# A change to a kernel

A Trainium2 kernel in Tile for eight cores. Each change is traced through the code before it is run; then its result is given, and at the end why.

## The inputs

From the reference program:

~~~python
kernel_name = 'mk_adaln_d1_jaxref_r4_ea7bb2'
~~~

The reference program's inputs, by name, type and shape, before any split over the cores:

~~~text
L0_attn_X: bfloat16 [2, 2048, 1024]
L0_attn_Wq: bfloat16 [1024, 1024]
L0_attn_Wk: bfloat16 [1024, 256]
L0_attn_Wv: bfloat16 [1024, 256]
L0_attn_Wo: bfloat16 [1024, 1024]
L0_ffn_W: bfloat16 [1024, 1024]
L0_ffn_b: bfloat16 [1024]
L0_ffn_A: bfloat16 [64, 1024]
L0_ffn_B: bfloat16 [1024, 64]
L0_ffn_gate_w: bfloat16 [4, 1024]
L0_ffn_gate_b: bfloat16 [4]
L0_c: bfloat16 [2, 1024]
L0_wmod: bfloat16 [1024, 6144]
~~~

## The kernel

This version passes the check below.

~~~python
import numpy as np
import ml_dtypes
from concourse import mybir
import concourse.bass as bass
from concourse.replica_groups import get_dma_mask_from_physical
from concourse.libnrt import logical_to_physical_core_id, CoreAddress
F32 = mybir.dt.float32
F16 = mybir.dt.float16
BF = mybir.dt.bfloat16
AF = mybir.ActivationFunctionType
ALU = mybir.AluOpType
AX = mybir.AxisListType
ET = mybir.EngineType
GROUP = [list(range(8))]
SCALE = float(1.0 / np.sqrt(np.float32(32.0)))
SHIFT = 60.0
NKM = 64
GAP = -1
BUDGET = 590
def input_shard_spec():
    return {}
def _tables():
    half = 16
    inv = 1.0 / (10000.0 ** (np.arange(half, dtype=np.float64) / half))
    pos = np.arange(2048, dtype=np.float64)
    ang = pos[:, None] * inv[None, :]
    cos, sin = np.cos(ang), np.sin(ang)
    kt = np.concatenate([cos, -sin, sin], axis=1).reshape(16, 128, 48).astype(np.float32)
    m = np.arange(128) % 16
    qc = cos[:, m].reshape(16, 128, 128).transpose(0, 2, 1)
    qs = sin[:, m].reshape(16, 128, 128).transpose(0, 2, 1)
    qt = np.stack([qc, qs], axis=2).astype(np.float16)
    return kt, qt
def _consts():
    ident = np.eye(128)
    rot = np.zeros((128, 128))
    for blk in range(4):
        for m in range(16):
            rot[blk * 32 + m + 16, blk * 32 + m] = -1.0
            rot[blk * 32 + m, blk * 32 + m + 16] = 1.0
    c16 = np.concatenate([ident, rot], axis=1).astype(np.float16)
    q = np.arange(128)[:, None]
    k = np.arange(NKM)[None, :]
    mask = np.where(k > q, -1e30, 0.0)
    kk, qq = np.arange(128)[:, None], np.arange(128)[None, :]
    tri = np.where(kk > qq, 0.0, 3e38)
    cbf = np.concatenate([ident, mask, tri], axis=1).astype(ml_dtypes.bfloat16)
    return c16, cbf
def kernel(tc, ins, outs):
    nc = tc.nc
    V, G, A, T = nc.vector, nc.gpsimd, nc.scalar, nc.tensor
    X = ins["L0_attn_X"]
    out = outs[0]
    kt_np, qt_np = _tables()
    c16_np, cbf_np = _consts()
    kt_d = nc.inline_tensor(kt_np, "ktab")
    qt_d = nc.inline_tensor(qt_np, "qtab")
    c16_d = nc.inline_tensor(c16_np, "c16")
    cbf_d = nc.inline_tensor(cbf_np, "cbf")
    CH = [(0, 0), (0, 1), (1, 0), (1, 1)]
    with tc.sbuf_pool(name="cst", bufs=1) as cp, tc.sbuf_pool(name="wrk", bufs=2) as wp, \
            tc.psum_pool(name="psS", bufs=2) as psS, tc.psum_pool(name="psO", bufs=1) as psO, \
            tc.psum_pool(name="psW", bufs=3) as psW, tc.manual_schedule():
        def psw(shape, dt, name):
            return psW.tile(shape, dt, name=name, tag="W")
        pid = nc.sync.partition_id()
        c_raw = cp.tile([16, 128], BF, name="c_raw")
        A.dma_start(out=c_raw[:], in_=ins["L0_c"][:, :].rearrange("b (k f) -> (b k) f", f=128))
        c16 = cp.tile([128, 256], F16, name="c16t")
        A.dma_start(out=c16[:], in_=c16_d[:, :])
        xs = {i: cp.tile([128, 1024], BF, name=f"x{i}") for i in range(4)}
        def load_x(i):
            b, hf = CH[i]
            nc.sync.dma_start(out=xs[i][:], in_=X[b, bass.ds(hf * 1024 + pid * 128, 128), :])
        wm = cp.tile([128, 8, 6, 128], BF, name="wm")
        wmv = ins["L0_wmod"][:, :].rearrange("(k p) (s f) -> p k s f", p=128, s=6)
        def load_wm(s):
            nc.sync.dma_start(out=wm[:, :, s, :], in_=wmv[:, :, s, bass.ds(pid * 128, 128)])
        load_wm(0)
        load_wm(1)
        load_x(0)
        Wkv = cp.tile([128, 8, 512], BF, name="Wkv")
        Wq = cp.tile([128, 8, 1024], BF, name="Wq")
        ktab = {hf: cp.tile([128, 48], F32, name=f"ktab{hf}") for hf in range(2)}
        qtab = {hf: cp.tile([128, 2, 128], F16, name=f"qtab{hf}") for hf in range(2)}
        cbf = cp.tile([128, 256 + NKM], BF, name="cbft")
        Wog = cp.tile([128, 8, 1024], F16, name="Wog")
        Wraw = Wog[:].bitcast(BF)
        Wo = cp.tile([128, 8, 1024], BF, name="Wo")
        agr = cp.tile([68, 1024], BF, name="agr")
        Br = cp.tile([128, 8, 64], BF, name="Br")
        BT = cp.tile([65, 1024], BF, name="BT")
        gbrow = cp.tile([1, 68], BF, name="gbrow")
        def load_tab(hf):
            nc.sync.dma_start(out=ktab[hf][:], in_=kt_d[bass.ds(hf * 8 + pid, 1), :, :].rearrange("o p f -> (o p) f"))
            nc.sync.dma_start(out=qtab[hf][:], in_=qt_d[bass.ds(hf * 8 + pid, 1), :, :, :].rearrange("o p c t -> (o p) c t"))
        def load_first():
            G.memset(Wkv[0:1, 0:1, 0:1], 0.0)
            load_tab(0)
            nc.sync.dma_start(out=Wkv[:, :, 0:256], in_=ins["L0_attn_Wk"][:, :].rearrange("(k p) f -> p k f", p=128))
            nc.sync.dma_start(out=Wkv[:, :, 256:512], in_=ins["L0_attn_Wv"][:, :].rearrange("(k p) f -> p k f", p=128))
            wqv = ins["L0_attn_Wq"][:, :].rearrange("(k p) f -> p k f", p=128)
            G.memset(Wq[0:1, 0:1, 0:1], 0.0)
            for h in range(2):
                nc.sync.dma_start(out=Wq[:, :, h * 512:h * 512 + 512], in_=wqv[:, :, h * 512:h * 512 + 512])
            load_x(1)
            nc.sync.dma_start(out=cbf[:], in_=cbf_d[:, :])
            load_tab(1)
        def load_rest():
            def held(t):
                V.memset(t, 0.0)
            for s in (2, 3, 4, 5):
                held(wm[0:1, 0, s, 0:1])
                load_wm(s)
                yield GAP
                yield GAP
            wv_ = ins["L0_ffn_W"][:, :].rearrange("(k p) f -> p k f", p=128)
            wo_ = ins["L0_attn_Wo"][:, :].rearrange("(k p) f -> p k f", p=128)
            for h in range(4):
                held(Wraw[0:1, h * 2, 0:1])
                nc.sync.dma_start(out=Wraw[:, h * 2:h * 2 + 2, :], in_=wv_[:, h * 2:h * 2 + 2, :])
                yield GAP
                yield GAP
            for i in (2, 3):
                held(xs[i][0:1, 0:1])
                load_x(i)
                yield GAP
            held(agr[0:1, 0:1])
            nc.sync.dma_start(out=agr[0:64, :], in_=ins["L0_ffn_A"][:, :])
            nc.sync.dma_start(out=agr[64:68, :], in_=ins["L0_ffn_gate_w"][:, :])
            nc.sync.dma_start(out=Br[:], in_=ins["L0_ffn_B"][:, :].rearrange("(k p) f -> p k f", p=128))
            nc.sync.dma_start(out=BT[64:65, :], in_=ins["L0_ffn_b"][:].unsqueeze(0))
            nc.sync.dma_start(out=gbrow[:, 64:68], in_=ins["L0_ffn_gate_b"][:].unsqueeze(0))
            yield GAP
            for h in range(4):
                held(Wo[0:1, h * 2, 0:1])
                nc.sync.dma_start(out=Wo[:, h * 2:h * 2 + 2, :], in_=wo_[:, h * 2:h * 2 + 2, :])
                yield GAP
                yield GAP
        id16 = c16[:, 0:128]
        rot16 = c16[:, 128:256]
        idbf = cbf[:, 0:128]
        maskbf = cbf[:, 128:128 + NKM]
        tri4 = cbf[:, 128 + NKM:256 + NKM].unsqueeze(1).to_broadcast([128, 4, 128])
        ones16 = cp.tile([128, 128], F16, name="ones16")
        V.memset(ones16[:], 1.0)
        V.memset(gbrow[:], 0.0)
        zw = cp.tile([128, 512], F16, name="zw")
        V.memset(zw[:], 0.0)
        def warm(n):
            p = psw([128, 512], F32, "warm")
            for _ in range(n):
                T.matmul(p[:], lhsT=ones16[:], rhs=zw[:], start=True, stop=True)
        QaB = [cp.tile([128, 2, 2, 512], F16, name=f"Qa{i}") for i in range(3)]
        for t in QaB:
            for p in range(2):
                G.memset(t[32 + 64 * p:64 + 64 * p, :, :, :], 0.0)
        mhalf = cp.tile([128, 1], F32, name="mhalf")
        V.memset(mhalf[:], -0.5)
        fin = Wq
        tmT = cp.tile([65, 128], F16, name="tmT")
        V.memset(tmT[64:65, :], 1.0)
        def coll(dst, src, then=None, **kw):
            with tc.collective(replica_groups=GROUP, shared_outs=[dst], sems=1) as cc:
                (s,) = cc.sems
                n = cc.remote_dma_broadcast_einops(dst, src, remote_sem=s, **kw)
                if then:
                    then()
                cc.wait_inc(s, n, acquire=[dst])
        def ln_stats(srcs, nm):
            st = wp.tile([128, 2, 6], F32, name=f"st{nm}", tag="st")
            for h in range(2):
                V.bn_stats(st[:, h, :], srcs[h])
            mv = wp.tile([128, 2], F32, name=f"mv{nm}", tag="mv")
            V.bn_aggr(mv[:], st[:])
            rs = wp.tile([128, 1], F32, name=f"rs{nm}", tag="rs")
            V.tensor_scalar(rs[:], mv[:, 1:2], 1e-5, None, op0=ALU.add)
            rstd = wp.tile([128, 1], F32, name=f"rstd{nm}", tag="rstd")
            G.tensor_tensor(rstd[:], rs[:], mhalf[:], op=ALU.pow)
            return mv, rstd
        def normed(src, nm):
            mv, rstd = ln_stats([src[:, 0:512], src[:, 512:1024]], nm)
            xn = wp.tile([128, 1024], F16, name=f"xn{nm}", tag="xn")
            V.tensor_scalar(xn[:], src, mv[:, 0:1], rstd[:], op0=ALU.subtract, op1=ALU.mult)
            return xn
        def trans(xn, mod, sh_col, sc_col, nm, act=False):
            pT = psw([128, 8, 128], F16, f"pT{nm}")
            for k in range(8):
                T.transpose(pT[:, k, :], xn[:, k * 128:k * 128 + 128], id16)
            hT = wp.tile([128, 8, 128], F16, name=f"hT{nm}", tag="hT")
            for k in range(8):
                if act and k % 2:
                    A.activation(hT[:, k, :], pT[:, k, :], AF.Identity, bias=mod[:, k, sh_col:sh_col + 1], scale=mod[:, k, sc_col:sc_col + 1])
                else:
                    V.tensor_scalar(hT[:, k, :], pT[:, k, :], mod[:, k, sc_col:sc_col + 1], mod[:, k, sh_col:sh_col + 1],
                                    op0=ALU.mult, op1=ALU.add)
            return hT
        e = cp.tile([16, 128], F32, name="e_c")
        A.activation(e[:], c_raw[:], AF.Exp, scale=-1.0)
        V.tensor_scalar(e[:], e[:], 1.0, None, op0=ALU.add)
        V.reciprocal(e[:], e[:])
        sl = cp.tile([16, 128], F16, name="silu")
        V.tensor_tensor(sl[:], c_raw[:], e[:], op=ALU.mult)
        ps = psw([128, 16], F16, "ps_c")
        T.transpose(ps[:], sl[:], c16[0:16, 0:16])
        csT = cp.tile([128, 2, 8], F16, name="csT")
        V.tensor_copy(csT[:].rearrange("p b k -> p (b k)"), ps[:])
        def mod_mm(secs, name):
            p = psw([128, len(secs), 2], F32, name)
            for n, s in enumerate(secs):
                for k in range(8):
                    T.matmul(p[:, n, :], lhsT=wm[:, k, s, :], rhs=csT[:, :, k], start=(k == 0), stop=(k == 7))
            return p
        warm(3)
        pA = mod_mm((0, 1), "ps_modA")
        mA = cp.tile([128, 2, 2], F32, name="mA")
        V.tensor_copy(mA[:, 0, :], pA[:, 0, :])
        V.tensor_scalar(mA[:, 1, :], pA[:, 1, :], 1.0, None, op0=ALU.add)
        modA = cp.tile([128, 8, 4], F32, name="modA")
        xn0 = normed(xs[0][:], "q0")
        coll(modA[:], mA[:].rearrange("p s b -> p (s b)"), then=load_first, repeat="R p f -> S p R f")
        warm(10)
        modBt = cp.tile([128, 8, 8], F32, name="modB")
        def mod_b():
            pB = mod_mm((2, 3, 4, 5), "ps_modB")
            mB = cp.tile([128, 4, 2], F32, name="mB")
            V.tensor_copy(mB[:, 1, :], pB[:, 1, :])
            V.tensor_scalar(mB[:, 2, :], pB[:, 2, :], 1.0, None, op0=ALU.add)
            g = cp.tile([128, 2, 2], F32, name="g_raw")
            V.tensor_copy(g[:, 0, :], pB[:, 0, :])
            V.tensor_copy(g[:, 1, :], pB[:, 3, :])
            sg = cp.tile([128, 2, 2], F32, name="g_sg")
            V.tensor_scalar(sg[:], g[:], 0.0, 2.0, op0=ALU.is_ge, op1=ALU.mult)
            V.tensor_scalar(sg[:], sg[:], 1.0, None, op0=ALU.subtract)
            V.tensor_tensor(g[:], g[:], sg[:], op=ALU.mult)
            V.tensor_scalar(g[:], g[:], 0.25, None, op0=ALU.max)
            V.tensor_tensor(mB[:, 0, :], g[:, 0, :], sg[:, 0, :], op=ALU.mult)
            V.tensor_tensor(mB[:, 3, :], g[:, 1, :], sg[:, 1, :], op=ALU.mult)
            yield 800
            coll(modBt[:], mB[:].rearrange("p s b -> p (s b)"), repeat="R p f -> S p R f")
            yield GAP
        recv, Qa, Ka = {}, {}, {}
        QC = 225
        def qkv(c, xn=None):
            b, hf = CH[c]
            if xn is None:
                xn = normed(xs[c][:], f"q{c}")
                yield GAP
                yield GAP
            hT = trans(xn, modA, b, 2 + b, f"q{c}", act=c == 0)
            yield 600
            yield GAP
            send = wp.tile([128, 8, QC], F16, name=f"send{c}", tag="send", bufs=1)
            pk = psw([128, 512], F32, f"pkv{c}")
            for k in range(8):
                T.matmul(pk[:], lhsT=hT[:, k, :], rhs=Wkv[:, k, :], start=(k == 0), stop=(k == 7))
                if k % 2:
                    yield 526
            kk = wp.tile([128, 8, 32], F16, name=f"kk{c}", tag="kk", bufs=1)
            V.tensor_copy(kk[:].rearrange("p h d -> p (h d)"), pk[:, 0:256])
            V.tensor_copy(send[:, :, 193:225], pk[:, 256:512].rearrange("p (h d) -> p h d", h=8))
            kr = wp.tile([128, 8, 32], F32, name=f"kr{c}", tag="kr", bufs=1)
            kr2 = wp.tile([128, 8, 32], F32, name=f"kr2{c}", tag="kr2", bufs=1)
            cosb = ktab[hf][:, 0:16].unsqueeze(1).to_broadcast([128, 8, 16])
            nsinb = ktab[hf][:, 16:32].unsqueeze(1).to_broadcast([128, 8, 16])
            sinb = ktab[hf][:, 32:48].unsqueeze(1).to_broadcast([128, 8, 16])
            G.memset(send[:, :, 160:193], 0.0)
            G.memset(send[:, :, 160:193:32], 1.0)
            G.tensor_tensor(kr[:, :, 0:16], kk[:, :, 0:16], cosb, op=ALU.mult)
            G.tensor_tensor(kr[:, :, 16:32], kk[:, :, 16:32], cosb, op=ALU.mult)
            G.tensor_tensor(kr2[:, :, 0:16], kk[:, :, 16:32], nsinb, op=ALU.mult)
            G.tensor_tensor(kr2[:, :, 16:32], kk[:, :, 0:16], sinb, op=ALU.mult)
            G.tensor_tensor(send[:, :, 128:160], kr[:], kr2[:], op=ALU.add)
            cb_ = qtab[hf][:, 0, :].unsqueeze(1).to_broadcast([128, 4, 128])
            sb_ = qtab[hf][:, 1, :].unsqueeze(1).to_broadcast([128, 4, 128])
            def proj(jh):
                pq = psw([128, 4, 128], F32, f"pq{c}{jh}")
                for j in range(4):
                    for k in range(8):
                        T.matmul(pq[:, j, :], lhsT=Wq[:, k, (jh * 4 + j) * 128:(jh * 4 + j) * 128 + 128], rhs=hT[:, k, :],
                                 start=(k == 0), stop=(k == 7))
                    yield 540
                q16 = wp.tile([128, 4, 128], F16, name=f"q16{c}{jh}", tag="q16")
                V.tensor_copy(q16[:], pq[:])
                qa = wp.tile([128, 4, 128], F16, name=f"qa{c}{jh}", tag="qa")
                V.tensor_tensor(qa[:], q16[:], cb_, op=ALU.mult)
                qs.append((q16, qa))
            def rope(jh):
                q16, qa = qs[jh]
                pr = psw([128, 4, 128], F32, f"pr{c}{jh}")
                T.matmul(pr[:].rearrange("p j t -> p (j t)"), lhsT=rot16, rhs=q16[:].rearrange("p j t -> p (j t)"), start=True, stop=True)
                qb = wp.tile([128, 4, 128], F16, name=f"qb{c}{jh}", tag="qb")
                V.tensor_tensor(qb[:], pr[:], sb_, op=ALU.mult)
                V.tensor_tensor(send[:, jh * 4:jh * 4 + 4, 0:128], qa[:], qb[:], op=ALU.add)
            qs = []
            yield from proj(0)
            yield from proj(1)
            rope(0)
            yield 263
            yield GAP
            rope(1)
            yield 263
            recv[c] = cp.tile([128, 8, QC], F16, name=f"recv{c}")
            coll(recv[c][:], send[:], rearrange="R p S f -> S p R f")
            for _ in range(4):
                yield GAP
        def unpack(c):
            b, hf = CH[c]
            r = recv[c]
            if hf == 0:
                Ka[b] = cp.tile([128, 2048], F16, name=f"Ka{b}")
            pk = psw([128, 8, 128], F16, f"pka{c}")
            for q in range(8):
                T.transpose(pk[0:64, q, :], r[:, q, 128:192], id16)
            cols = slice(hf * 1024, hf * 1024 + 1024)
            qa = Qa[c] = QaB[c % 3]
            for g in range(4):
                V.tensor_copy(qa[64 * (g // 2):64 * (g // 2) + 32, :, g % 2, :].rearrange("p u (r t) -> p u r t", r=4),
                              r[32 * g:32 * g + 32, :, 0:128].rearrange("p (u r) t -> p u r t", u=2))
            if c == 0:
                A.activation(Ka[b][0:64, cols], pk[0:64].rearrange("p q t -> p (q t)"), AF.Copy)
            else:
                V.tensor_copy(Ka[b][0:64, cols], pk[0:64].rearrange("p q t -> p (q t)"))
            V.tensor_copy(Ka[b][64:128, cols], Ka[b][0:64, cols])
            yield 600
            yield GAP
            yield GAP
            for hb in range(2):
                mneg = wp.tile([128, 2, 2, 4], F16, name=f"mneg{c}{hb}", tag="mneg")
                pm = [psw([128, 2, 4, NKM], F32, f"pm{c}{hb}{p}") for p in range(2)]
                for qq in range(4):
                    qb = hb * 4 + qq
                    masked = hf == 0 and qb * 128 < NKM
                    for sl_ in range(2):
                        for p in range(2):
                            o = pm[p][:, sl_, qq, :]
                            if masked:
                                T.matmul(o, lhsT=idbf, rhs=maskbf, start=True, stop=False)
                            T.matmul(o, lhsT=qa[64 * p:64 * p + 32, hb, sl_, qq * 128:qq * 128 + 128],
                                     rhs=Ka[b][64 * p:64 * p + 32, 0:NKM], start=not masked, stop=True)
                for p in range(2):
                    V.tensor_reduce(mneg[:, p, :, :], pm[p][:], axis=AX.X, op=ALU.max, negate=True)
                yield 600
                yield GAP
                pt = psw([16, 128], F16, f"pmt{c}{hb}")
                T.transpose(pt[:], mneg[:].rearrange("p a b c -> p (a b c)"), id16)
                mt = wp.tile([16, 128], F16, name=f"mt{c}{hb}", tag="mt")
                V.tensor_scalar(mt[:], pt[:], -SHIFT / SCALE, None, op0=ALU.add)
                for p in range(2):
                    nc.sync.dma_start(out=qa[32 + 64 * p:33 + 64 * p, hb, :, :].rearrange("o s (q t) -> o (s q) t", t=128),
                                      in_=mt[8 * p:8 * p + 8, :])
            for _ in range(3):
                yield GAP
        WT = cp.tile([128, 8, 1024], BF, name="WT")
        Wg = cp.tile([128, 8, 1024], F16, name="Wg")
        AGT = cp.tile([128, 8, 68], BF, name="AGT")
        BTg = cp.tile([65, 1024], F16, name="BTg")
        def prep_weights():
            for k in range(8):
                p = psw([128, 8, 128], BF, f"pw{k}")
                for o in range(8):
                    T.transpose(p[:, o, :], Wraw[:, o, k * 128:k * 128 + 128], idbf)
                A.activation(WT[:, k, :], p[:].rearrange("p o f -> p (o f)"), AF.Copy)
                yield 540
                yield GAP
        def prep_small():
            p = psw([128, 8, 68], BF, "pag")
            for k in range(8):
                T.transpose(p[:, k, :], agr[:, k * 128:k * 128 + 128], cbf[0:68, 0:68])
            V.tensor_copy(AGT[:], p[:])
            yield 300
            yield GAP
            p = psw([64, 1024], BF, "pbt")
            for k in range(8):
                T.transpose(p[:, k * 128:k * 128 + 128], Br[:, k, :], idbf)
            V.tensor_copy(BT[0:64, :], p[:])
            yield 540
            yield GAP
        gbc = {}
        wmf = wm[:].rearrange("p k s f -> p (k s f)").bitcast(F16)
        def gate_bc():
            for n, col in ((0, 0), (1, 6)):
                for b in range(2):
                    dg = wmf[:, 4096 + b * 1024:5120 + b * 1024].rearrange("p (j t) -> p j t", j=8)
                    G.tensor_tensor(dg, id16.unsqueeze(1).to_broadcast([128, 8, 128]),
                                    modBt[:, :, col + b:col + b + 1].to_broadcast([128, 8, 128]), op=ALU.mult)
                    gbc[n, b] = wmf[:, (n * 2 + b) * 1024:(n * 2 + b) * 1024 + 1024]
            for n, col in ((0, 0), (1, 6)):
                for b in range(2):
                    dg = wmf[:, 4096 + b * 1024:5120 + b * 1024].rearrange("p (j t) -> p j t", j=8)
                    G.tensor_tensor(dg, id16.unsqueeze(1).to_broadcast([128, 8, 128]),
                                    modBt[:, :, col + b:col + b + 1].to_broadcast([128, 8, 128]), op=ALU.mult)
                    yield GAP
                    yield GAP
                    gt = gbc[n, b]
                    for h in range(2):
                        p = psw([128, 512], F32, f"pg{n}{b}{h}")
                        T.matmul(p[:], lhsT=ones16[:], rhs=dg[:, h * 4:h * 4 + 4, :].rearrange("p j t -> p (j t)"), start=True, stop=True)
                        V.tensor_copy(gt[:, h * 512:h * 512 + 512], p[:])
                    yield 526
                    yield GAP
        def fold(b):
            for j in range(8):
                G.tensor_tensor(Wog[:, j, :], Wo[:, j, :], gbc[0, b], op=ALU.mult)
                yield GAP
            for j in range(8):
                G.tensor_tensor(Wg[:, j, :], WT[:, j, :], gbc[1, b], op=ALU.mult)
                yield GAP
            G.tensor_tensor(BTg[:], BT[:], gbc[1, b][0:65, :], op=ALU.mult)
            yield GAP
        OTr = {}
        def post(c):
            b, hf = CH[c]
            ot = OTr[c]
            x1 = wp.tile([128, 1024], F32, name=f"x1{c}", tag="x1", bufs=1)
            for h in range(2):
                hs = slice(h * 512, h * 512 + 512)
                p = psw([128, 512], F32, f"px1{c}{h}")
                for j in range(8):
                    T.matmul(p[:], lhsT=ot[:, j, :], rhs=Wog[:, j, hs], start=(j == 0), stop=(j == 7))
                    if j % 2:
                        yield 526
                V.tensor_tensor(x1[:, hs], p[:], xs[c][:, hs], op=ALU.add)
            xn = normed(x1[:], f"p{c}")
            for _ in range(3):
                yield GAP
            hT = trans(xn, modBt, 2 + b, 4 + b, f"p{c}", act=c == 3)
            yield 600
            yield GAP
            yield GAP
            tg = psw([128, 68], F32, f"tg{c}")
            T.matmul(tg[:], lhsT=ones16[0:1, :], rhs=gbrow[:], start=True, stop=False)
            for k in range(8):
                T.matmul(tg[:], lhsT=hT[:, k, :], rhs=AGT[:, k, :], start=False, stop=(k == 7))
            ts = wp.tile([128, 68], F32, name=f"ts{c}", tag="ts")
            V.tensor_copy(ts[:], tg[:])
            yield 320
            L = wp.tile([128, 3], F32, name=f"L{c}", tag="L")
            R_ = wp.tile([128, 3], F32, name=f"R{c}", tag="R")
            s = [ts[:, 64 + q:65 + q] for q in range(4)]
            V.tensor_copy(L[:, 0:1], s[0])
            V.tensor_copy(R_[:, 2:3], s[3])
            V.tensor_tensor(L[:, 1:2], s[0], s[1], op=ALU.max)
            V.tensor_tensor(R_[:, 1:2], s[2], s[3], op=ALU.max)
            V.tensor_tensor(L[:, 2:3], L[:, 1:2], s[2], op=ALU.max)
            V.tensor_tensor(R_[:, 0:1], R_[:, 1:2], s[1], op=ALU.max)
            V.tensor_tensor(L[:], L[:], R_[:], op=ALU.is_lt)
            tm = wp.tile([128, 64], F16, name=f"tm{c}", tag="tm")
            V.tensor_copy(tm[:, 0:8], ts[:, 0:8])
            for n, (a0, a1) in enumerate(((8, 16), (16, 32), (32, 64))):
                V.tensor_scalar(tm[:, a0:a1], ts[:, a0:a1], L[:, n:n + 1], None, op0=ALU.mult)
            ob = wp.tile([128, 1024], BF, name=f"ob{c}", tag="ob", bufs=2)
            for h in range(2):
                hs = slice(h * 512, h * 512 + 512)
                p = psw([128, 512], F32, f"pf{c}{h}")
                for k in range(8):
                    T.matmul(p[:], lhsT=hT[:, k, :], rhs=Wg[:, k, hs], start=(k == 0), stop=False)
                    if k % 2:
                        yield 526
                if h == 0:
                    pt = psw([64, 128], F16, f"ptm{c}")
                    T.transpose(pt[:], tm[:], id16)
                    V.tensor_copy(tmT[0:64, :], pt[:])
                    yield 60
                    yield GAP
                T.matmul(p[:], lhsT=tmT[:], rhs=BTg[:, hs], start=False, stop=True)
                V.tensor_tensor(ob[:, hs], p[:], x1[:, hs], op=ALU.add)
                yield 263
            obs[c] = ob
        obs = {}
        def deliver(c):
            b, hf = CH[c]
            ob = obs[c]
            with tc.collective(replica_groups=GROUP, shared_outs=[fin[:]], sems=1, alternate_barrier_sems=True) as cc:
                (sm,) = cc.sems
                for arm in tc.SwitchCoreId([ET.Pool], n=128):
                    rank = arm.logical % 8
                    tgt = arm.logical - rank
                    def phys(l):
                        return logical_to_physical_core_id(l, arm.node_id_4)
                    ta = CoreAddress.from_physical(phys(tgt))
                    if rank:
                        mask = get_dma_mask_from_physical(int(arm) % 128, phys(tgt))
                        cc.remote_dma(fin[:, rank, :], ob[:], remote_sem=sm, pid=ta.pnc, routing_id=ta.rid, dma_engine_mask=mask)
                    else:
                        cc.wait_entry_barrier(synchronizes=[fin[:]])
                        tot = 0
                        for q in range(1, 8):
                            tot += bin(get_dma_mask_from_physical(phys(tgt + q), phys(tgt))).count("1")
                        cc.wait_inc(sm, tot, acquire=[fin[:]])
            base = hf * 1024
            nc.sync.dma_start(out=out[b, base:base + 128, :], in_=ob[:])
            nc.sync.dma_start(out=out[b, base + 128:base + 1024, :].rearrange("(r p) f -> p r f", p=128), in_=fin[:, 1:8, :])
            yield GAP
        class Fill:
            def __init__(self):
                self.live = []
                self.done = set()
            def add(self, name, *gens):
                def chain():
                    for g in gens:
                        yield from g() if callable(g) else g
                self.live.append((name, chain()))
            def step(self, budget):
                used = 0
                resting = set()
                while used < budget:
                    for item in list(self.live):
                        if item[0] in resting:
                            continue
                        try:
                            got = next(item[1])
                        except StopIteration:
                            self.live.remove(item)
                            self.done.add(item[0])
                            break
                        if got == GAP:
                            resting.add(item[0])
                            continue
                        used += got
                        break
                    else:
                        break
                return used
            def drain(self, name):
                while name not in self.done:
                    self.step(400)
        fill = Fill()
        credit = [0.0]
        def filler(budget):
            credit[0] = min(credit[0] + budget, 2 * budget)
            if credit[0] > 0:
                credit[0] -= fill.step(credit[0])
        ORDER = [0, 1, 2, 3]
        blocks = []
        for c in ORDER:
            b, hf = CH[c]
            for il in range(4):
                i = hf * 4 + il
                for kb in range(2 * i + 2):
                    blocks.append((c, il, kb, 2 * i + 2))
        Ss, OTs = {}, {}
        Ocur = [None]
        def emit_S(n):
            c, il, kb, nkb = blocks[n]
            b, hf = CH[c]
            if il == 0 and kb == 0:
                fill.drain(f"in{c}")
            lo = 128 if kb == nkb - 1 else 0
            S = psS.tile([128, 4, 256], F32, name=f"S{n}", tag="S")
            for p in range(2):
                T.matmul(S[:, 2 * p:2 * p + 2, lo:256], lhsT=Ka[b][64 * p:64 * p + 64, kb * 128:kb * 128 + 128],
                         rhs=Qa[c][64 * p:64 * p + 64, il // 2, :, (il % 2) * 256 + lo:(il % 2) * 256 + 256], start=True, stop=True)
            P = wp.tile([128, 4, 256], BF, name=f"P{n}", tag="P", bufs=3)
            A.activation(P[:, :, lo:256], S[:, :, lo:256], AF.Exp, scale=SCALE)
            if kb >= nkb - 2:
                V.tensor_tensor(P[:, :, lo:lo + 128], P[:, :, lo:lo + 128], tri4, op=ALU.min)
            Ss[n] = P
        def emit_PV(n):
            c, il, kb, nkb = blocks[n]
            b, hf = CH[c]
            P = Ss.pop(n)
            if kb == 0:
                Ocur[0] = psO.tile([128, 2, 4, 33], F32, name=f"O{n}", tag="O")
                if il == 0:
                    OTs[c] = wp.tile([128, 8, 128], F16, name=f"OT{c}", tag="OT")
            O = Ocur[0]
            v = recv[b * 2 + kb // 8][:, kb % 8, 192:225]
            last = kb == nkb - 1
            for u in range(1 if last else 0, 2):
                for h in range(4):
                    T.matmul(O[:, u, h, :], lhsT=P[:, h, u * 128:u * 128 + 128], rhs=v,
                             start=(kb == 0 and u == 0 and h == 0), stop=(kb == nkb - 1 - (1 - u)), skip_group_check=True)
            if last:
                osb = wp.tile([128, 2, 4, 33], F32, name=f"osb{n}", tag="osb")
                V.tensor_copy(osb[:], O[:])
                rc = wp.tile([128, 2, 4, 1], F32, name=f"rc{n}", tag="rc")
                V.reciprocal(rc[:], osb[:, :, :, 0:1])
                on = wp.tile([128, 2, 4, 32], F16, name=f"on{n}", tag="on")
                V.tensor_tensor(on[:], osb[:, :, :, 1:33], rc[:].to_broadcast([128, 2, 4, 32]), op=ALU.mult)
                return lambda: finish_q(c, il, on)
        def finish_q(c, il, on):
            pt = psw([128, 2, 128], F16, f"pon{c}{il}")
            for u in range(2):
                T.transpose(pt[:, u, :], on[:, u, :, :].rearrange("p h d -> p (h d)"), id16)
            V.tensor_copy(OTs[c][:, 2 * il:2 * il + 2, :], pt[:])
            if il == 3:
                OTr[c] = wp.tile([128, 8, 128], F16, name=f"OTr{c}", tag="OTr")
                coll(OTr[c][:], OTs[c][:], rearrange="R p S f -> S p R f")
        def rest(n):
            for _ in range(n):
                yield GAP
        fill.add("in0", lambda: qkv(0, xn0), lambda: unpack(0))
        fill.add("in1", lambda: qkv(1), lambda: unpack(1))
        fill.drain("in0")
        fill.add("ld", load_rest)
        started = set()
        def enter(c):
            if c == 1:
                fill.drain("ld")
                fill.add("in2", lambda: qkv(2), lambda: unpack(2))
                fill.add("post0", mod_b, prep_weights, prep_small, gate_bc, lambda: fold(0), lambda: post(0))
            elif c == 2:
                fill.drain("post0")
                fill.add("in3", lambda: qkv(3), lambda: unpack(3))
            elif c == 3:
                fill.add("post1", lambda: deliver(0), lambda: post(1), lambda: deliver(1), lambda: fold(1), lambda: rest(1),
                         lambda: post(2), lambda: deliver(2))
        emit_S(0)
        deferred = []
        for n in range(len(blocks)):
            c, il, kb, nkb = blocks[n]
            if c not in started:
                started.add(c)
                enter(c)
            if n + 1 < len(blocks):
                emit_S(n + 1)
            filler(BUDGET)
            for d in deferred:
                d()
            deferred = []
            d = emit_PV(n)
            if d:
                deferred.append(d)
        for d in deferred:
            d()
        fill.drain("post1")
        fill.add("post3", lambda: post(3), lambda: deliver(3))
        fill.drain("post3")
~~~

## The check

Each version is built for the chip and then run in the instruction-level simulator with its race detector on. The run must end, and the outputs must be finite and agree with the reference within bounds. A version can fail by a data race, a semaphore race, a deadlock, NaN or inf, wrong values, a read of memory that it has not written, or a refusal by the build. The simulator fills memory that was never written with NaN and refuses most reads of bytes that still belong to an earlier tile. Tile gives a tile its slot at its first write; tiles of one tag take their slots in the order in which the code first writes them, while other ready work may be reordered; a deadlock over slots is found when the kernel is built. The race detector takes semaphore waits and drains, with what follows from them, as order. Queue order serves between TensorE's matmuls and transposes, except in the row-tile case below; on another engine it does not order a compute instruction's write after an earlier compute instruction's read, whatever the distance. It also counts as data races, when nothing orders them, two engines on one PSUM bank and 32-partition quadrant, reads included; two matmuls from different row tiles of one tiling mode into one bank and quadrant; and two Pool instructions in which different Q7 cores both read or both write the same 16 partitions, the cores being counted from each operand's start partition. A wait on an engine's compute instruction covers its earlier compute instructions. Most reads of SBUF or PSUM bytes last written under another tensor's name are refused, padding included.

## Change 1, to the kernel above

~~~diff
--- before.py
+++ after.py
@@ -15,8 +15,10 @@
 SCALE = float(1.0 / np.sqrt(np.float32(32.0)))
 SHIFT = 60.0
 NKM = 64
-GAP = -1
-BUDGET = 590
+def wait(ns):
+    return -ns
+GAP = wait(1000)
+BUDGET = {0: 590, 1: 620, 2: 620, 3: 500}
 def input_shard_spec():
     return {}
 def _tables():
@@ -80,6 +82,7 @@
         load_wm(1)
         load_x(0)
         Wkv = cp.tile([128, 8, 512], BF, name="Wkv")
+        nc.sync.dma_start(out=Wkv[:, :, 0:256], in_=ins["L0_attn_Wk"][:, :].rearrange("(k p) f -> p k f", p=128))
         Wq = cp.tile([128, 8, 1024], BF, name="Wq")
         ktab = {hf: cp.tile([128, 48], F32, name=f"ktab{hf}") for hf in range(2)}
         qtab = {hf: cp.tile([128, 2, 128], F16, name=f"qtab{hf}") for hf in range(2)}
@@ -95,9 +98,8 @@
             nc.sync.dma_start(out=ktab[hf][:], in_=kt_d[bass.ds(hf * 8 + pid, 1), :, :].rearrange("o p f -> (o p) f"))
             nc.sync.dma_start(out=qtab[hf][:], in_=qt_d[bass.ds(hf * 8 + pid, 1), :, :, :].rearrange("o p c t -> (o p) c t"))
         def load_first():
-            G.memset(Wkv[0:1, 0:1, 0:1], 0.0)
+            G.memset(Wkv[0:1, 0:1, 256:257], 0.0)
             load_tab(0)
-            nc.sync.dma_start(out=Wkv[:, :, 0:256], in_=ins["L0_attn_Wk"][:, :].rearrange("(k p) f -> p k f", p=128))
             nc.sync.dma_start(out=Wkv[:, :, 256:512], in_=ins["L0_attn_Wv"][:, :].rearrange("(k p) f -> p k f", p=128))
             wqv = ins["L0_attn_Wq"][:, :].rearrange("(k p) f -> p k f", p=128)
             G.memset(Wq[0:1, 0:1, 0:1], 0.0)
@@ -145,16 +147,19 @@
         ones16 = cp.tile([128, 128], F16, name="ones16")
         V.memset(ones16[:], 1.0)
         V.memset(gbrow[:], 0.0)
-        zw = cp.tile([128, 512], F16, name="zw")
-        V.memset(zw[:], 0.0)
         def warm(n):
-            p = psw([128, 512], F32, "warm")
-            for _ in range(n):
-                T.matmul(p[:], lhsT=ones16[:], rhs=zw[:], start=True, stop=True)
+            p = psw([128, 256], F32, "warm")
+            for _ in range(2 * n):
+                T.matmul(p[:], lhsT=ones16[:], rhs=c16[:], start=True, stop=True)
         QaB = [cp.tile([128, 2, 2, 512], F16, name=f"Qa{i}") for i in range(3)]
-        for t in QaB:
-            for p in range(2):
-                G.memset(t[32 + 64 * p:64 + 64 * p, :, :, :], 0.0)
+        KaB = [[cp.tile([128, 2048], F16, name=f"Ka{b}{p}") for p in range(2)] for b in range(2)]
+        def zero_bufs():
+            for i, t in enumerate(QaB):
+                for p in range(2):
+                    G.memset(t[32 + 64 * p:64 + 64 * p, :, :, :], 0.0)
+                if i < 2:
+                    G.memset(KaB[i][0][64:128, :], 0.0)
+                    G.memset(KaB[i][1][0:64, :], 0.0)
         mhalf = cp.tile([128, 1], F32, name="mhalf")
         V.memset(mhalf[:], -0.5)
         fin = Wq
@@ -217,8 +222,11 @@
         V.tensor_copy(mA[:, 0, :], pA[:, 0, :])
         V.tensor_scalar(mA[:, 1, :], pA[:, 1, :], 1.0, None, op0=ALU.add)
         modA = cp.tile([128, 8, 4], F32, name="modA")
+        def first_then():
+            load_first()
+            zero_bufs()
         xn0 = normed(xs[0][:], "q0")
-        coll(modA[:], mA[:].rearrange("p s b -> p (s b)"), then=load_first, repeat="R p f -> S p R f")
+        coll(modA[:], mA[:].rearrange("p s b -> p (s b)"), then=first_then, repeat="R p f -> S p R f")
         warm(10)
         modBt = cp.tile([128, 8, 8], F32, name="modB")
         def mod_b():
@@ -247,7 +255,7 @@
                 xn = normed(xs[c][:], f"q{c}")
                 yield GAP
                 yield GAP
-            hT = trans(xn, modA, b, 2 + b, f"q{c}", act=c == 0)
+            hT = trans(xn, modA, b, 2 + b, f"q{c}")
             yield 600
             yield GAP
             send = wp.tile([128, 8, QC], F16, name=f"send{c}", tag="send", bufs=1)
@@ -257,8 +265,13 @@
                 if k % 2:
                     yield 526
             kk = wp.tile([128, 8, 32], F16, name=f"kk{c}", tag="kk", bufs=1)
-            V.tensor_copy(kk[:].rearrange("p h d -> p (h d)"), pk[:, 0:256])
-            V.tensor_copy(send[:, :, 193:225], pk[:, 256:512].rearrange("p (h d) -> p h d", h=8))
+            def copy(o, i):
+                if c == 0:
+                    A.activation(o, i, AF.Copy)
+                else:
+                    V.tensor_copy(o, i)
+            copy(kk[:].rearrange("p h d -> p (h d)"), pk[:, 0:256])
+            copy(send[:, :, 193:225], pk[:, 256:512].rearrange("p (h d) -> p h d", h=8))
             kr = wp.tile([128, 8, 32], F32, name=f"kr{c}", tag="kr", bufs=1)
             kr2 = wp.tile([128, 8, 32], F32, name=f"kr2{c}", tag="kr2", bufs=1)
             cosb = ktab[hf][:, 0:16].unsqueeze(1).to_broadcast([128, 8, 16])
@@ -266,11 +279,11 @@
             sinb = ktab[hf][:, 32:48].unsqueeze(1).to_broadcast([128, 8, 16])
             G.memset(send[:, :, 160:193], 0.0)
             G.memset(send[:, :, 160:193:32], 1.0)
-            G.tensor_tensor(kr[:, :, 0:16], kk[:, :, 0:16], cosb, op=ALU.mult)
-            G.tensor_tensor(kr[:, :, 16:32], kk[:, :, 16:32], cosb, op=ALU.mult)
-            G.tensor_tensor(kr2[:, :, 0:16], kk[:, :, 16:32], nsinb, op=ALU.mult)
-            G.tensor_tensor(kr2[:, :, 16:32], kk[:, :, 0:16], sinb, op=ALU.mult)
-            G.tensor_tensor(send[:, :, 128:160], kr[:], kr2[:], op=ALU.add)
+            V.tensor_tensor(kr[:, :, 0:16], kk[:, :, 0:16], cosb, op=ALU.mult)
+            V.tensor_tensor(kr[:, :, 16:32], kk[:, :, 16:32], cosb, op=ALU.mult)
+            V.tensor_tensor(kr2[:, :, 0:16], kk[:, :, 16:32], nsinb, op=ALU.mult)
+            V.tensor_tensor(kr2[:, :, 16:32], kk[:, :, 0:16], sinb, op=ALU.mult)
+            V.tensor_tensor(send[:, :, 128:160], kr[:], kr2[:], op=ALU.add)
             cb_ = qtab[hf][:, 0, :].unsqueeze(1).to_broadcast([128, 4, 128])
             sb_ = qtab[hf][:, 1, :].unsqueeze(1).to_broadcast([128, 4, 128])
             def proj(jh):
@@ -281,7 +294,7 @@
                                  start=(k == 0), stop=(k == 7))
                     yield 540
                 q16 = wp.tile([128, 4, 128], F16, name=f"q16{c}{jh}", tag="q16")
-                V.tensor_copy(q16[:], pq[:])
+                copy(q16[:], pq[:])
                 qa = wp.tile([128, 4, 128], F16, name=f"qa{c}{jh}", tag="qa")
                 V.tensor_tensor(qa[:], q16[:], cb_, op=ALU.mult)
                 qs.append((q16, qa))
@@ -289,26 +302,28 @@
                 q16, qa = qs[jh]
                 pr = psw([128, 4, 128], F32, f"pr{c}{jh}")
                 T.matmul(pr[:].rearrange("p j t -> p (j t)"), lhsT=rot16, rhs=q16[:].rearrange("p j t -> p (j t)"), start=True, stop=True)
-                qb = wp.tile([128, 4, 128], F16, name=f"qb{c}{jh}", tag="qb")
+                qb = wp.tile([128, 4, 128], F16, name=f"qb{c}{jh}", tag="qb", bufs=1)
                 V.tensor_tensor(qb[:], pr[:], sb_, op=ALU.mult)
                 V.tensor_tensor(send[:, jh * 4:jh * 4 + 4, 0:128], qa[:], qb[:], op=ALU.add)
             qs = []
             yield from proj(0)
-            yield from proj(1)
+            it = proj(1)
+            yield next(it)
+            yield next(it)
             rope(0)
             yield 263
-            yield GAP
+            yield from it
+            yield wait(1300)
             rope(1)
             yield 263
             recv[c] = cp.tile([128, 8, QC], F16, name=f"recv{c}")
             coll(recv[c][:], send[:], rearrange="R p S f -> S p R f")
-            for _ in range(4):
-                yield GAP
+            yield wait(5000)
         def unpack(c):
             b, hf = CH[c]
             r = recv[c]
             if hf == 0:
-                Ka[b] = cp.tile([128, 2048], F16, name=f"Ka{b}")
+                Ka[b] = KaB[b]
             pk = psw([128, 8, 128], F16, f"pka{c}")
             for q in range(8):
                 T.transpose(pk[0:64, q, :], r[:, q, 128:192], id16)
@@ -318,14 +333,20 @@
                 V.tensor_copy(qa[64 * (g // 2):64 * (g // 2) + 32, :, g % 2, :].rearrange("p u (r t) -> p u r t", r=4),
                               r[32 * g:32 * g + 32, :, 0:128].rearrange("p (u r) t -> p u r t", u=2))
             if c == 0:
-                A.activation(Ka[b][0:64, cols], pk[0:64].rearrange("p q t -> p (q t)"), AF.Copy)
+                A.activation(Ka[b][0][0:64, cols], pk[0:64].rearrange("p q t -> p (q t)"), AF.Copy)
             else:
-                V.tensor_copy(Ka[b][0:64, cols], pk[0:64].rearrange("p q t -> p (q t)"))
-            V.tensor_copy(Ka[b][64:128, cols], Ka[b][0:64, cols])
+                V.tensor_copy(Ka[b][0][0:64, cols], pk[0:64].rearrange("p q t -> p (q t)"))
             yield 600
-            yield GAP
-            yield GAP
-            for hb in range(2):
+            V.tensor_copy(Ka[b][1][64:128, cols], Ka[b][0][0:64, cols])
+            yield wait(1800)
+            yield from row_max(c, 0)
+            if c:
+                yield from row_max(c, 1)
+            yield wait(3000)
+        def row_max(c, hb):
+            b, hf = CH[c]
+            qa = Qa[c]
+            if True:
                 mneg = wp.tile([128, 2, 2, 4], F16, name=f"mneg{c}{hb}", tag="mneg")
                 pm = [psw([128, 2, 4, NKM], F32, f"pm{c}{hb}{p}") for p in range(2)]
                 for qq in range(4):
@@ -337,11 +358,11 @@
                             if masked:
                                 T.matmul(o, lhsT=idbf, rhs=maskbf, start=True, stop=False)
                             T.matmul(o, lhsT=qa[64 * p:64 * p + 32, hb, sl_, qq * 128:qq * 128 + 128],
-                                     rhs=Ka[b][64 * p:64 * p + 32, 0:NKM], start=not masked, stop=True)
+                                     rhs=Ka[b][p][64 * p:64 * p + 32, 0:NKM], start=not masked, stop=True)
                 for p in range(2):
                     V.tensor_reduce(mneg[:, p, :, :], pm[p][:], axis=AX.X, op=ALU.max, negate=True)
                 yield 600
-                yield GAP
+                yield wait(1500)
                 pt = psw([16, 128], F16, f"pmt{c}{hb}")
                 T.transpose(pt[:], mneg[:].rearrange("p a b c -> p (a b c)"), id16)
                 mt = wp.tile([16, 128], F16, name=f"mt{c}{hb}", tag="mt")
@@ -349,8 +370,6 @@
                 for p in range(2):
                     nc.sync.dma_start(out=qa[32 + 64 * p:33 + 64 * p, hb, :, :].rearrange("o s (q t) -> o (s q) t", t=128),
                                       in_=mt[8 * p:8 * p + 8, :])
-            for _ in range(3):
-                yield GAP
         WT = cp.tile([128, 8, 1024], BF, name="WT")
         Wg = cp.tile([128, 8, 1024], F16, name="Wg")
         AGT = cp.tile([128, 8, 68], BF, name="AGT")
@@ -422,9 +441,8 @@
                         yield 526
                 V.tensor_tensor(x1[:, hs], p[:], xs[c][:, hs], op=ALU.add)
             xn = normed(x1[:], f"p{c}")
-            for _ in range(3):
-                yield GAP
-            hT = trans(xn, modBt, 2 + b, 4 + b, f"p{c}", act=c == 3)
+            yield wait(3000)
+            hT = trans(xn, modBt, 2 + b, 4 + b, f"p{c}")
             yield 600
             yield GAP
             yield GAP
@@ -496,41 +514,40 @@
             def __init__(self):
                 self.live = []
                 self.done = set()
+                self.now = 0.0
+                self.ready = {}
             def add(self, name, *gens):
                 def chain():
                     for g in gens:
-                        yield from g() if callable(g) else g
+                        yield from g()
                 self.live.append((name, chain()))
+                self.ready[name] = self.now
             def step(self, budget):
                 used = 0
-                resting = set()
                 while used < budget:
-                    for item in list(self.live):
-                        if item[0] in resting:
+                    for name, it in list(self.live):
+                        if self.ready[name] > self.now:
                             continue
                         try:
-                            got = next(item[1])
+                            got = next(it)
                         except StopIteration:
-                            self.live.remove(item)
-                            self.done.add(item[0])
+                            self.live.remove((name, it))
+                            self.done.add(name)
                             break
-                        if got == GAP:
-                            resting.add(item[0])
+                        if got < 0:
+                            self.ready[name] = self.now - got
                             continue
                         used += got
+                        self.now += got
                         break
                     else:
                         break
                 return used
             def drain(self, name):
                 while name not in self.done:
-                    self.step(400)
+                    if not self.step(400):
+                        self.now += 200
         fill = Fill()
-        credit = [0.0]
-        def filler(budget):
-            credit[0] = min(credit[0] + budget, 2 * budget)
-            if credit[0] > 0:
-                credit[0] -= fill.step(credit[0])
         ORDER = [0, 1, 2, 3]
         blocks = []
         for c in ORDER:
@@ -541,16 +558,19 @@
                     blocks.append((c, il, kb, 2 * i + 2))
         Ss, OTs = {}, {}
         Ocur = [None]
-        def emit_S(n):
+        def emit_S(n, paired):
             c, il, kb, nkb = blocks[n]
             b, hf = CH[c]
             if il == 0 and kb == 0:
                 fill.drain(f"in{c}")
+            if c == 0 and il == 2 and kb == 0:
+                fill.drain("in0b")
             lo = 128 if kb == nkb - 1 else 0
             S = psS.tile([128, 4, 256], F32, name=f"S{n}", tag="S")
             for p in range(2):
-                T.matmul(S[:, 2 * p:2 * p + 2, lo:256], lhsT=Ka[b][64 * p:64 * p + 64, kb * 128:kb * 128 + 128],
-                         rhs=Qa[c][64 * p:64 * p + 64, il // 2, :, (il % 2) * 256 + lo:(il % 2) * 256 + 256], start=True, stop=True)
+                rows = slice(64 * p, 64 * p + 64) if paired else slice(0, 128)
+                T.matmul(S[:, 2 * p:2 * p + 2, lo:256], lhsT=Ka[b][p][rows, kb * 128:kb * 128 + 128],
+                         rhs=Qa[c][rows, il // 2, :, (il % 2) * 256 + lo:(il % 2) * 256 + 256], start=True, stop=True)
             P = wp.tile([128, 4, 256], BF, name=f"P{n}", tag="P", bufs=3)
             A.activation(P[:, :, lo:256], S[:, :, lo:256], AF.Exp, scale=SCALE)
             if kb >= nkb - 2:
@@ -572,7 +592,7 @@
                     T.matmul(O[:, u, h, :], lhsT=P[:, h, u * 128:u * 128 + 128], rhs=v,
                              start=(kb == 0 and u == 0 and h == 0), stop=(kb == nkb - 1 - (1 - u)), skip_group_check=True)
             if last:
-                osb = wp.tile([128, 2, 4, 33], F32, name=f"osb{n}", tag="osb")
+                osb = wp.tile([128, 2, 4, 33], F32, name=f"osb{n}", tag="osb", bufs=1)
                 V.tensor_copy(osb[:], O[:])
                 rc = wp.tile([128, 2, 4, 1], F32, name=f"rc{n}", tag="rc")
                 V.reciprocal(rc[:], osb[:, :, :, 0:1])
@@ -587,43 +607,57 @@
             if il == 3:
                 OTr[c] = wp.tile([128, 8, 128], F16, name=f"OTr{c}", tag="OTr")
                 coll(OTr[c][:], OTs[c][:], rearrange="R p S f -> S p R f")
-        def rest(n):
-            for _ in range(n):
-                yield GAP
+        def need(*names):
+            def g():
+                while not all(n in fill.done for n in names):
+                    yield wait(500)
+            return g
+        def send_O(c):
+            def g():
+                while c not in OTr:
+                    yield wait(500)
+                yield wait(5000)
+            return g
         fill.add("in0", lambda: qkv(0, xn0), lambda: unpack(0))
+        while 0 not in recv:
+            fill.step(100) or setattr(fill, "now", fill.now + 100)
         fill.add("in1", lambda: qkv(1), lambda: unpack(1))
         fill.drain("in0")
+        fill.add("in0b", lambda: row_max(0, 1))
         fill.add("ld", load_rest)
-        started = set()
-        def enter(c):
-            if c == 1:
-                fill.drain("ld")
-                fill.add("in2", lambda: qkv(2), lambda: unpack(2))
-                fill.add("post0", mod_b, prep_weights, prep_small, gate_bc, lambda: fold(0), lambda: post(0))
-            elif c == 2:
-                fill.drain("post0")
-                fill.add("in3", lambda: qkv(3), lambda: unpack(3))
-            elif c == 3:
-                fill.add("post1", lambda: deliver(0), lambda: post(1), lambda: deliver(1), lambda: fold(1), lambda: rest(1),
-                         lambda: post(2), lambda: deliver(2))
-        emit_S(0)
+        fill.add("wt", need("ld"), mod_b, prep_weights, prep_small)
+        fill.add("gate", need("wt"), gate_bc, lambda: fold(0))
+        fill.add("in2", need("in1"), lambda: qkv(2), lambda: unpack(2))
+        fill.add("in3", need("in2"), lambda: qkv(3), lambda: unpack(3))
+        fill.add("post0", need("gate", "in2"), lambda: post(0))
+        fill.add("out0", need("in3", "post0"), lambda: deliver(0))
+        fill.add("post1", need("post0"), send_O(1), lambda: post(1))
+        fill.add("fold1", need("post1"), lambda: fold(1))
+        fill.add("out1", need("out0", "post1"), lambda: deliver(1))
+        fill.add("post2", need("fold1"), send_O(2), lambda: post(2))
+        fill.add("out2", need("out1", "post2"), lambda: deliver(2))
+        emit_S(0, False)
         deferred = []
+        carry = 0.0
+        paired = False
         for n in range(len(blocks)):
             c, il, kb, nkb = blocks[n]
-            if c not in started:
-                started.add(c)
-                enter(c)
+            start = fill.now
             if n + 1 < len(blocks):
-                emit_S(n + 1)
-            filler(BUDGET)
+                emit_S(n + 1, paired)
+            carry = min(carry + BUDGET[c], 900)
+            got = fill.step(carry)
+            carry -= got
+            paired = got >= 400
             for d in deferred:
                 d()
             deferred = []
             d = emit_PV(n)
             if d:
                 deferred.append(d)
+            fill.now = max(start + 950, fill.now + 680)
         for d in deferred:
             d()
-        fill.drain("post1")
+        fill.drain("out2")
         fill.add("post3", lambda: post(3), lambda: deliver(3))
         fill.drain("post3")
~~~

### Trace

1. The hunks, in order.
 - `GAP` becomes `wait(1000)` = -1000 and `BUDGET` a dict per chunk.
 - The `Wk` load into `Wkv[:, :, 0:256]` moves ahead of `load_first`, and the Pool memset goes to column 256.
 - `warm` uses `c16` as the moving operand, in a [128, 256] F32 PSUM tile; `zw` goes.
 - `Ka` splits into `KaB[b][p]`, zeroed halves; the Pool memsets move into the first collective's `then`.
 - `trans` loses `act`. For c == 0, `copy` runs on ScalarE.
 - The key rope moves to VectorE; tag `qb` gets one slot; `rope(0)` now sits inside `proj(1)`.
 - `unpack` is split into `row_max`; chunk 0's second half becomes "in0b".
 - `Fill` gets a clock `now` and a `ready` time per name.
 - `emit_S` takes `paired`: 64 rows or all 128. Tag `osb` gets one slot.
 - `enter(c)`, with its drains of "ld" and "post0", goes. `need(...)` and `send_O` replace it.

2. `Wkv` load. The DMA writes columns 0:256 and the memset column 256, so the bytes are disjoint. The `Wv` DMA follows that memset as a tracked write after write. Does `warm` read unwritten bytes? `c16` is filled by `A.dma_start(out=c16[:], ...)` earlier, and the output is 1 KiB in one bank. This closes.

3. Zero halves. With `paired` false the contraction covers rows 0:128 of `Ka[b][p]`. Rows 64:128 of `KaB[b][0]` and rows 0:64 of `KaB[b][1]` come from `G.memset`. The other halves come from the `pk[0:64]` copy and `V.tensor_copy(Ka[b][1][64:128, cols], ...)`. Qa holds finite values in all four 32-row blocks: data in 0:32 and 64:96, zeros plus the maximum row in the others. The other p's terms are therefore multiplied by zero.

4. Row tiles. `S` is [128, 4, 256] F32, 4 KiB: p = 0 writes bank 0 and p = 1 bank 1, so the paired 64-row tiles never share a bank. PSUM totals 2x2 + 1 + 3 = 8 banks.

5. Tag "W", three slots. `qkv` holds one tile across yields, two briefly in `rope(0)`. `post` holds one, two briefly with `ptm`. `row_max` takes two with none held in its own chain. One qkv chain and one post chain can overlap, so the peak is three. No excess there.

6. ScalarE `copy` and VectorE key rope: `kk`, `send`, `kr` stay in SBUF, `pk` and `pq` are readable by both engines, and the dtypes match earlier use. These are legal.

7. The removed drains. Earlier, `enter(1)` ran `fill.drain("ld")` and only then added "in2". Now "in2" has `need("in1")` alone. `qkv(2)` begins with `normed(xs[c][:], ...)`, reading `xs[2]`. The only writers of `xs[2]` are `held(xs[i][0:1, 0:1])` and `load_x(i)` in `load_rest`, after 8 GAPs for `wm` and 8 for `Wraw`: the 17th resume of "ld". Is "ld" that far along when "in1" ends? The clock in `Fill` is deterministic, so it can be run by hand.

8. Clock during the drain of "in0", with t = 0 where "in1" is added (`recv[0]` just set, "in0" ready at 4900).
 - "in1": GAP to 1000, GAP to 2000, 600 to 2600, GAP to 3600, three 526 to 5178.
 - "in0": 600 to 5778, then a wait until 7578.
 - "in1": 526 to 6304, three 540 to 7924.
 - "in0": `row_max` 600 to 8524, wait until 10024.
 - "in1": three 540 to 10144. "in0" then waits until 13144.
 - "in1": 263 to 10407, two 540 to 11487, wait until 12787, reached by idle steps at 12887; `rope(1)` 263 to 13150.
 - "in0" ends; "in1" issues its collective and waits until 18150.
 "ld" is added at 13150.

9. Clock in the block loop, chunk 0.
 - n=0 at 13150: "in0b" uses 600, the budget is spent, "ld" is not reached. Next 14430.
 - n=1: "ld" resume 1, ready 15430. Next 15380.
 - n=2: 15430 > 15380, nothing. Next 16330.
 - n=3: "in0b" ends, "ld" resume 2 (ready 17330). Next 17280.
 - n=4: nothing. n=5 at 18230: "in1" 600, wait until 20630; "ld" resume 3. Next 19510.
 - n=7 at 20460: resume 4. n=8 at 21410: "in1" 600, resume 5.
 - n=10 at 23640: "in1" 600, resume 6. Next 24920.
 - n=12 at 25870: "in1" waits until 28870; "ld" resume 7.
 - n=14 at 27770: resume 8. n=15 at 28720: nothing.
 - n=16 at 29670: "in1" raises StopIteration and is done; the loop restarts. "ld" makes resume 9, the first `Wraw` load. Then "in2", past its 500 poll, finds "in1" done and starts `qkv(2)`.

10. At that point "ld" is at resume 9 and `load_x(2)` stands at resume 17. `V.bn_stats(st[:, h, :], srcs[h])` is thus emitted on `xs[2]` before any instruction has written it. Does another line close this? `need("in1")` mentions no "ld", and `emit_S` drains only "in0b" and "in{c}". Program order gives this read no producer, so no semaphore can carry the dependency; the later load would merely be ordered after it. A margin of eight resumes, each at least 1000 ns, is too wide for a slip in the hand count to reverse.

11. Other places. `fin` reuses `Wq`: "out0" needs "in3", which closes it. `mod_b` and `prep_weights` sit behind `need("ld")`. Dropping the drain of "post0" leaves `OTr[2]` needing the slot of `OTr[0]`; that depends on pacing much later in the order.

12. Ranking. The read of `xs[2]` ahead of its load is fixed by the emission order on every schedule. The tile has not been written when VectorE reads it, so the expected report is a read of unwritten memory. A build refusal or NaN would be the same fault named differently. The forecast is a failure by an unwritten read.

Verdict before the run: it reads memory that it has not written, or goes out of bounds (chance of passing: 4 in 100).

### Result

The version read memory that it had not written, or went out of bounds.

~~~text
concourse.bass_interp.WorkerFailure: Worker process crashed during simulation: 1 (exit code 1), 2 (exit code 1), 3 (exit code 1), 4 (exit code 1), 5 (exit code 1), 6 (exit code 1), 7 (exit code 1), 8 (exit code 1)
Worker 1 raised RuntimeError: Attempt to read data for sbuf tensor x2_119 (id: 10) accessed memory that's uninitialized
(The other workers' errors are in this exception's `raised`, and on stderr.)
~~~

## Trying a fix

Step 10 found it: x2_119 in the message is the tile `xs[2]`, read by `normed` in `qkv(2)` once `need("in1")` passes at n=16, while `load_x(2)` stands at resume 17 of "ld". The two x loads have to be emitted earlier; `load_rest` can issue them first.

~~~diff
--- before.py
+++ after.py
@@ -112,4 +112,8 @@
             def held(t):
                 V.memset(t, 0.0)
+            for i in (2, 3):
+                held(xs[i][0:1, 0:1])
+                load_x(i)
+                yield GAP
             for s in (2, 3, 4, 5):
                 held(wm[0:1, 0, s, 0:1])
@@ -123,8 +127,4 @@
                 nc.sync.dma_start(out=Wraw[:, h * 2:h * 2 + 2, :], in_=wv_[:, h * 2:h * 2 + 2, :])
                 yield GAP
-                yield GAP
-            for i in (2, 3):
-                held(xs[i][0:1, 0:1])
-                load_x(i)
                 yield GAP
             held(agr[0:1, 0:1])
~~~

`load_x(2)` and `load_x(3)` now fall at resumes 1 and 2, by n=3, ahead of both readers. "ld" yields the same number of GAPs, so the clock and every other chain's order stay as built, slots included. The wm, Wraw and Wo loads slip two resumes, but their readers wait on "ld". No space is added. What remains is a second fault behind the first, perhaps in a late pool slot or a race. Chance of passing: 77 in 100.

The patched version passed the check.

The patched version passed, not run on a chip. That confirms the late `xs[2]` load and a cure: both loads now precede `qkv(2)`, with no added wait. It gives up no part of the change. The try's "wm, Wraw and Wo loads slip two resumes" is wrong for Wo, whose resumes stay the same. "in2" still names no load in its `need`; `need("in1", "ld")` would be the place to fix it.

## Why change 1 failed

Under Tile, a read emitted before any writer of its bytes has no producer, so Tile adds no wait that protects it. The rule comes from the code and from the check, which refuses most reads of memory never written, this one by VectorE included.

Before the change, `enter(1)` ran `fill.drain("ld")` and only then added "in2", so all loads of `load_rest` were emitted before `qkv(2)` at any pace.

A chip would be harmed: VectorE would take statistics of whatever bytes SBUF held, and the load would come after.

The trace in hindsight. Step 7 raised the lost drain, and steps 8 to 10 decided it; the recount agrees with them. In step 1 it is the two calls of `trans` that lose `act`, while its definition keeps the parameter.

Step 11 left the `OTr` slot wait open on pacing. The patched version still lacks the "post0" drain and passes, so this is settled for its order. That pass also bears out steps 3, 4 and 5 on the zeroed halves, the row tiles and the three "W" slots, in the simulator.

To carry over. When a blocking drain before a consumer is replaced by a list of named needs, check that the list still contains, directly or through another name, every generator that writes the consumer's inputs. Where it does not, count how many resumes that generator has made when the consumer starts.
